# A change to a kernel

A Trainium2 kernel in Tile for eight cores. Each change is traced through the code before it is run; then its result is given, and at the end why.

## The inputs

From the reference program:

~~~python
kernel_name = 'mk_adaln_d1_jaxref_r4_17a8f1'
_drawn_inputs = setup_float32
def setup_float32(seed: int=0):
    np.random.seed(seed)
    _w = jnp.asarray
    def _L0_attn_setup():
        import jax, jax.numpy as jnp
        import numpy as np
        B, S, D_MODEL, D_K = (4, 512, 256, 1)
        D_QKV = D_MODEL * D_K
        MASK_NEG = -9000000000000000.0
        def _scaled_dot_product_attention(q, k, v):
            d_k = k.shape[-1]
            scores = jnp.einsum('bqd,bkd->bqk', q, k) / jnp.sqrt(jnp.float32(d_k))
            scores = jnp.triu(scores, k=0)
            scores = jnp.where(scores == 0, MASK_NEG, scores)
            attn = jax.nn.softmax(scores, axis=-1)
            return jnp.einsum('bqk,bkd->bqd', attn, v)
        key = jax.random.key(0)
        kx, kw = jax.random.split(key)
        x = jax.random.normal(kx, (B, S, D_MODEL), dtype=jnp.float32)
        W = jax.random.normal(kw, (D_MODEL, 3 * D_QKV), dtype=jnp.float32) * (1.0 / np.sqrt(D_MODEL))
        return {'x': x, 'W': W}
    _L0_attn_in = _L0_attn_setup()
    def _L0_ffn_setup():
        import jax, jax.numpy as jnp
        import numpy as np
        TOP_K = 2
        key = jax.random.key(0)
        k1, k2, k3, k4, k5 = jax.random.split(key, 5)
        B, S, D, F, E = (2, 256, 256, 512, 8)
        return {'x': jax.random.normal(k1, (B, S, D), dtype=jnp.float32), 'router_kernel_DE': jax.random.normal(k2, (D, E), dtype=jnp.float32) * 0.02, 'kernel_gating_EDF': jax.random.normal(k3, (E, D, F), dtype=jnp.float32) * 0.02, 'kernel_up_EDF': jax.random.normal(k4, (E, D, F), dtype=jnp.float32) * 0.02, 'kernel_down_EFD': jax.random.normal(k5, (E, F, D), dtype=jnp.float32) * 0.02}
    _L0_ffn_in = _L0_ffn_setup()
    _L0_c = _w((lambda *s: np.random.randn(*s).astype(np.float32) * 0.05)(4, 256))
    _L0_wmod = _w((lambda *s: np.random.randn(*s).astype(np.float32) * 0.05)(256, 6 * 256) * 256 ** (-0.5))
    _d = {'L0_attn_x': _L0_attn_in['x'], 'L0_attn_W': _L0_attn_in['W'], 'L0_ffn_router_kernel_DE': _L0_ffn_in['router_kernel_DE'], 'L0_ffn_kernel_gating_EDF': _L0_ffn_in['kernel_gating_EDF'], 'L0_ffn_kernel_up_EDF': _L0_ffn_in['kernel_up_EDF'], 'L0_ffn_kernel_down_EFD': _L0_ffn_in['kernel_down_EFD'], 'L0_c': _L0_c, 'L0_wmod': _L0_wmod}
    _x0 = _d['L0_attn_x']
    _d['L0_attn_x'] = jax.random.normal(jax.random.fold_in(jax.random.key(0), 1), (4, 1024, 256), dtype=_x0.dtype)
    del _x0
    return _d
def setup_float32(seed=0):
    import zlib
    import numpy as np
    out = dict(_drawn_inputs(seed))
    spreads = {}
    factors = {'L0_ffn_router_kernel_DE': 8.0,
     'L0_ffn_kernel_gating_EDF': 8.0,
     'L0_ffn_kernel_up_EDF': 8.0,
     'L0_ffn_kernel_down_EFD': 8.0}
    for name, (base, spread) in spreads.items():
        noise = np.random.default_rng([zlib.crc32(name.encode()), seed]).standard_normal(out[name].shape)
        drawn = base * np.exp(spread * noise) if base else spread * noise
        out[name] = jnp.asarray(drawn.astype(out[name].dtype))
    for name, factor in factors.items():
        out[name] = (out[name] * factor).astype(out[name].dtype)
    return out
def setup_inputs():
    return {k: jnp.asarray(v).astype(jnp.bfloat16) for k, v in setup_float32(0).items()}
~~~

## The kernel

This version passes the check below.

~~~python
import concourse.bass as bass
import concourse.tile as tile
from concourse import mybir
from concourse.masks import make_identity
BF = mybir.dt.bfloat16
F32 = mybir.dt.float32
U32 = mybir.dt.uint32
ALU = mybir.AluOpType
ACT = mybir.ActivationFunctionType
AX = mybir.AxisListType
NEG = -9.0e15
CAP = 96
def input_shard_spec():
    return {
        "L0_attn_x": (("core_a", "core_b"), None, None),
        "L0_c": (("core_a", "core_b"), None),
    }
def kernel(tc, ins, outs):
    nc = tc.nc
    x = ins["L0_attn_x"]
    W = ins["L0_attn_W"]
    R = ins["L0_ffn_router_kernel_DE"]
    Kg = ins["L0_ffn_kernel_gating_EDF"]
    Ku = ins["L0_ffn_kernel_up_EDF"]
    Kd = ins["L0_ffn_kernel_down_EFD"]
    cin = ins["L0_c"]
    Wm = ins["L0_wmod"]
    out = outs[0]
    pid = nc.partition_id()
    half = pid % 2
    ET = mybir.EngineType
    with (
        tc.sbuf_pool(name="const", bufs=1) as cp,
        tc.sbuf_pool(name="work", bufs=2) as wp,
        tc.psum_pool(name="ps", bufs=3) as pp,
        tc.psum_pool(name="ps2", bufs=2) as pp2,
        tc.psum_pool(name="ps3", bufs=1) as pp3,
    ):
        xk = cp.tile([128, 4, 2, 256], BF, name="xk")
        xv = x[0].rearrange("(t p two) d -> p t two d", p=128, two=2)
        cT = cp.tile([128, 2], BF, name="cT")
        Wmt = cp.tile([128, 2, 1536], BF, name="Wmt")
        Wmv = Wm.rearrange("(t p) f -> p t f", p=128)
        Wt = cp.tile([128, 2, 768], BF, name="Wt")
        Wv_ = W.rearrange("(t p) f -> p t f", p=128)
        nc.sync.dma_start(out=xk[:, 2:4], in_=xv[:, 2:4])
        with nc.allow_non_contiguous_dma(reason="small column load"):
            nc.scalar.dma_start(out=cT[:], in_=cin[0].rearrange("(t p) -> p t", p=128))
        nc.sync.dma_start(out=Wt[:, :, 0:512], in_=Wv_[:, :, 0:512])
        nc.sync.dma_start(out=Wmt[:, :, 0:512], in_=Wmv[:, :, 0:512])
        nc.sync.dma_start(out=xk[:, 0:2], in_=xv[:, 0:2])
        nc.sync.dma_start(out=Wmt[:, :, 512:768], in_=Wmv[:, :, 512:768])
        nc.sync.dma_start(out=Wt[:, :, 512:768], in_=Wv_[:, :, 512:768])
        nc.sync.dma_start(out=Wmt[:, :, 768:1536], in_=Wmv[:, :, 768:1536])
        Rt = cp.tile([128, 2, 8], BF, name="Rt")
        nc.sync.dma_start(out=Rt[:], in_=R.rearrange("(t p) e -> p t e", p=128))
        Kgt = cp.tile([128, 8, 2, 512], BF, name="Kgt")
        Kut = cp.tile([128, 8, 2, 512], BF, name="Kut")
        Kdt = cp.tile([128, 8, 4, 256], BF, name="Kdt")
        for e in range(8):
            nc.sync.dma_start(out=Kgt[:, e], in_=Kg[e].rearrange("(t p) f -> p t f", p=128))
            nc.sync.dma_start(out=Kut[:, e], in_=Ku[e].rearrange("(t p) f -> p t f", p=128))
            nc.sync.dma_start(out=Kdt[:, e], in_=Kd[e].rearrange("(t p) f -> p t f", p=128))
        nc.scalar.preload_act_table_set("natural_log_exp_and_others")
        eps = cp.tile([128, 1], F32, name="eps")
        nc.vector.memset(eps[:], 1e-5)
        ident = cp.tile([128, 128], BF, name="ident")
        make_identity(nc, ident[:])
        tri = cp.tile([128, 130], BF, name="tri")
        nc.gpsimd.memset(tri[:], 0.0)
        nc.gpsimd.affine_select(
            out=tri[:], in_=tri[:], pattern=[[1, 130]], compare_op=ALU.is_ge,
            fill=NEG, base=-1, channel_multiplier=-1,
        )
        identf = cp.tile([128, 128], F32, name="identf")
        make_identity(nc, identf[:])
        cumL = cp.tile([128, 128], BF, name="cumL")
        nc.gpsimd.memset(cumL[:], 1.0)
        nc.gpsimd.affine_select(
            out=cumL[:], in_=cumL[:], pattern=[[1, 128]], compare_op=ALU.is_gt,
            fill=0.0, base=0, channel_multiplier=-1,
        )
        onesb = cp.tile([128, 128], BF, name="onesb")
        nc.gpsimd.memset(onesb[:], 1.0)
        io8 = cp.tile([128, 8], F32, name="io8")
        nc.gpsimd.iota(io8[:], pattern=[[1, 8]], base=0, channel_multiplier=0, allow_small_or_imprecise_dtypes=True)
        ioS = cp.tile([128, CAP, 8], BF, name="ioS")
        nc.gpsimd.iota(ioS[:], pattern=[[1, CAP], [0, 8]], base=1, channel_multiplier=0, allow_small_or_imprecise_dtypes=True)
        nhalf = cp.tile([128, 8], F32, name="nhalf")
        nc.gpsimd.memset(nhalf[:], -0.5)
        ecst = cp.tile([128, 16], F32, name="ecst")
        nc.gpsimd.memset(ecst[:], 2.718281828459045)
        sc = cp.tile([128, 2], F32, name="sc")
        scb = cp.tile([128, 2], BF, name="scb")
        scB = cp.tile([128, 2, 128], BF, name="scB")
        modc = cp.tile([128, 8], F32, name="modc")
        SA, CA, SB, CB = 0, 2, 4, 6
        def mod_cols(pair, gs):
            ps = pp.tile([128, 512], F32, name="modc_ps", tag="mm")
            for m, g in enumerate(gs):
                for dt in range(2):
                    for kt in range(2):
                        nc.tensor.matmul(
                            ps[:, m * 2 + dt : m * 2 + dt + 1],
                            lhsT=Wmt[:, kt, g * 256 + dt * 128 : g * 256 + dt * 128 + 128],
                            rhs=scb[:, kt : kt + 1], start=(kt == 0), stop=(kt == 1),
                        )
            o = pair * 4
            nc.vector.tensor_copy(out=modc[:, o : o + 2], in_=ps[:, 0:2])
            nc.vector.tensor_scalar_add(modc[:, o + 2 : o + 4], ps[:, 2:4], 1.0)
        st1 = cp.tile([128, 4, 6], F32, name="st1")
        rs1 = cp.tile([128, 4, 2], F32, name="rs1")
        n1 = cp.tile([128, 4, 2, 256], BF, name="n1")
        nT = cp.tile([128, 2, 4, 256], BF, name="nT")
        def bn1(t):
            nc.vector.bn_stats(out=st1[:, t], in_=xk[:, t].rearrange("p j d -> p d j"))
        def rstd1(t0):
            sv6 = st1[:, t0 : t0 + 2].rearrange("p t (j k) -> p t j k", k=3)
            nc.scalar.activation(out=rs1[:, t0 : t0 + 2], in_=sv6[:, :, :, 2], func=ACT.Ln, bias=eps[:], scale=1.0 / 256)
            nc.scalar.activation(out=rs1[:, t0 : t0 + 2], in_=rs1[:, t0 : t0 + 2], func=ACT.Exp, scale=-0.5)
        def norm1(t):
            for j in range(2):
                nc.vector.tensor_scalar(out=n1[:, t, j], in0=xk[:, t, j], scalar1=st1[:, t, 3 * j + 1 : 3 * j + 2],
                                        scalar2=rs1[:, t, j : j + 1], op0=ALU.subtract, op1=ALU.mult)
        def nT_pe(g):
            tps = []
            for dt in range(2):
                tp = pp.tile([128, 512], BF, name="tp", tag="mm")
                for jj in range(4):
                    nc.tensor.transpose(tp[:, jj * 128 : jj * 128 + 128],
                                        n1[:, 2 * g + jj // 2, jj % 2, dt * 128 : dt * 128 + 128], ident[:])
                tps.append(tp)
            return tps
        def nT_ev(g, tps):
            for dt in range(2):
                dst = nT[:, dt, 2 * g : 2 * g + 2].rearrange("p a b -> p (a b)")
                if dt == 0:
                    nc.scalar.copy(out=dst, in_=tps[dt][:])
                else:
                    nc.vector.tensor_copy(out=dst, in_=tps[dt][:])
        wT = cp.tile([128, 2, 2, 256], BF, name="wT")
        cas = cp.tile([128, 2], F32, name="cas")
        sab = cp.tile([128, 2], BF, name="sab")
        M1 = cp.tile([128, 2, 256], BF, name="M1")
        q0 = cp.tile([128, 2], BF, name="q0")
        g0c = cp.tile([128, 2], F32, name="g0c")
        GT = cp.tile([128, 2, 4, 128], BF, name="GT")
        mask = cp.tile([128, 256], BF, name="mask")
        def G_pe(g):
            gps = pp.tile([128, 512], F32, name="gps", tag="mm")
            for d2 in range(2):
                for d1 in range(2):
                    nc.tensor.matmul(gps[:, d2 * 256 : d2 * 256 + 256], lhsT=M1[:, d1, d2 * 128 : d2 * 128 + 128],
                                     rhs=nT[:, d1, 2 * g : 2 * g + 2, bass.ds(half * 128, 128)],
                                     start=(d1 == 0), stop=(d1 == 1))
            return gps
        def G_ev(g, gps):
            for d2 in range(2):
                dst = GT[:, d2, 2 * g : 2 * g + 2].rearrange("p a b -> p (a b)")
                src = gps[:, d2 * 256 : d2 * 256 + 256]
                if d2 == 0:
                    nc.scalar.activation(out=dst, in_=src, func=ACT.Identity, scale=modc[:, CA + d2 : CA + d2 + 1],
                                         bias=g0c[:, d2 : d2 + 1])
                else:
                    nc.vector.tensor_scalar(out=dst, in0=src, scalar1=modc[:, CA + d2 : CA + d2 + 1],
                                            scalar2=g0c[:, d2 : d2 + 1], op0=ALU.mult, op1=ALU.add)
        gab = cp.tile([128, 512], F32, name="gab")
        gw = cp.tile([128, 256], F32, name="gw")
        def gate_pe(g):
            gp = pp.tile([128, 512], F32, name="gp", tag="mm")
            for kt in range(2):
                nc.tensor.matmul(gp[:, 0:256], lhsT=scB[:, kt], rhs=Wmt[:, kt, g * 256 : g * 256 + 256],
                                 start=(kt == 0), stop=(kt == 1))
            return gp
        def gate_ev(k, gp):
            dst = gab[:, k * 256 : k * 256 + 256]
            nc.vector.tensor_scalar(out=gw[:], in0=gp[:, 0:256], scalar1=0.0, scalar2=-1.0e30, op0=ALU.is_lt, op1=ALU.mult)
            nc.vector.scalar_tensor_tensor(out=gw[:], in0=gp[:, 0:256], scalar=0.25, in1=gw[:], op0=ALU.max, op1=ALU.add)
            nc.vector.scalar_tensor_tensor(out=dst, in0=gp[:, 0:256], scalar=-0.25, in1=gw[:], op0=ALU.min, op1=ALU.max)
        Wv = cp.tile([128, 2, 256], BF, name="Wv")
        sv = cp.tile([128, 256], F32, name="sv")
        xr = cp.tile([128, 4, 256], F32, name="xr")
        saB = cp.tile([128, 2, 128], BF, name="saB")
        Rf = cp.tile([128, 2, 8], F32, name="Rf")
        Rc = cp.tile([128, 2, 8], F32, name="Rc")
        bR = cp.tile([128, 8], F32, name="bR")
        sbB = cp.tile([128, 2, 128], F32, name="sbB")
        o256 = cp.tile([128, 128], F32, name="o256")
        nc.gpsimd.memset(o256[:], 1.0 / 256.0)
        def sv_pe():
            sv_ps = pp.tile([128, 512], F32, name="sv_ps", tag="mm")
            for dt in range(2):
                nc.tensor.matmul(sv_ps[:, 0:256], lhsT=saB[:, dt], rhs=Wt[:, dt, 512:768], start=(dt == 0), stop=(dt == 1))
            return sv_ps
        def sv_ev(sv_ps):
            nc.vector.tensor_tensor(out=sv[:], in0=sv_ps[:, 0:256], in1=gab[:, 0:256], op=ALU.mult)
            for t in (2, 3, 0, 1):
                nc.gpsimd.tensor_tensor(out=xr[:, t], in0=xk[:, t, bass.ds(half, 1), :].squeeze(1), in1=sv[:], op=ALU.add)
        def Wv_ev():
            for dt in range(2):
                nc.vector.scalar_tensor_tensor(out=Wv[:, dt], in0=Wt[:, dt, 512:768], scalar=modc[:, CA + dt : CA + dt + 1],
                                               in1=gab[:, 0:256], op0=ALU.mult, op1=ALU.mult)
        def router_pool():
            nc.gpsimd.tensor_copy(out=Rf[:], in_=Rt[:])
            nc.gpsimd.tensor_tensor(out=Rc[:], in0=Rf[:], in1=modc[:, CB : CB + 2].unsqueeze(2).to_broadcast([128, 2, 8]),
                                    op=ALU.mult)
            nc.gpsimd.tensor_copy(out=sbB[:], in_=modc[:, SB : SB + 2].unsqueeze(2).to_broadcast([128, 2, 128]))
        def router_pe():
            r_ps = pp.tile([128, 512], F32, name="r_ps", tag="mm")
            for dt in range(2):
                nc.tensor.matmul(r_ps[:, 0:8], lhsT=o256[:], rhs=Rc[:, dt], start=(dt == 0), stop=(dt == 1))
            for dt in range(2):
                nc.tensor.matmul(r_ps[:, 8:16], lhsT=sbB[:, dt], rhs=Rf[:, dt], start=(dt == 0), stop=(dt == 1))
            nc.vector.tensor_tensor(out=Rc[:], in0=Rc[:], in1=r_ps[:, 0:8].unsqueeze(1).to_broadcast([128, 2, 8]),
                                    op=ALU.subtract)
            nc.vector.tensor_copy(out=bR[:], in_=r_ps[:, 8:16])
        PT = cp.tile([128, 8, 512], BF, name="PT")
        rsum = cp.tile([128, 4], F32, name="rsum")
        x2 = cp.tile([128, 4, 256], F32, name="x2")
        UT = cp.tile([128, 2, 512], BF, name="UT")
        nTf = nT[:].rearrange("p a t k -> p a (t k)")
        def S_pe(t):
            nk = 1024 - 256 * t
            S = pp2.tile([128, 1024], F32, name="S", tag="S")
            for c0 in range(0, nk, 512):
                cw = min(512, nk - c0)
                for kt in range(2):
                    nc.tensor.matmul(S[:, c0 : c0 + cw], lhsT=GT[:, kt, t],
                                     rhs=nTf[:, kt, 256 * t + c0 : 256 * t + c0 + cw],
                                     start=(kt == 0), stop=(kt == 1 and c0 > 0))
                if c0 == 0:
                    nc.tensor.matmul(S[:, 0:256], lhsT=ident[:], rhs=mask[:], start=False, stop=True)
            return S
        def S_max(t, S):
            nk = 1024 - 256 * t
            nm = wp.tile([128, 1], F32, name="nm", bufs=4)
            nc.vector.tensor_reduce(out=nm[:], in_=S[:, 0:nk], axis=AX.X, op=ALU.max, negate=True)
            return nm
        def S_exp(t, S, nm):
            nk = 1024 - 256 * t
            P = wp.tile([128, 1024], BF, name="P")
            sm = wp.tile([128, 1], F32, name="sm", bufs=4)
            nc.scalar.activation(out=P[:, 0:nk], in_=S[:, 0:nk], func=ACT.Exp, bias=nm[:], scale=1.0, accum_out=sm[:])
            return P, sm
        def PT_pe(t, P, j0):
            nk = 1024 - 256 * t
            jn = min(4, nk // 128 - j0)
            tp = pp.tile([128, 512], BF, name="tpP", tag="mm")
            for jj in range(jn):
                nc.tensor.transpose(tp[:, jj * 128 : jj * 128 + 128], P[:, (j0 + jj) * 128 : (j0 + jj) * 128 + 128], ident[:])
            return tp, jn
        def PT_ev(t, j0, r, eng):
            tp, jn = r
            o = PT[:, 2 * t + j0 : 2 * t + j0 + jn, t * 128 : t * 128 + 128]
            i = tp[:, 0 : jn * 128].rearrange("p (a b) -> p a b", b=128)
            if eng == "v":
                nc.vector.tensor_copy(out=o, in_=i)
            else:
                nc.scalar.copy(out=o, in_=i)
        def rsum_ev(t, sm):
            nc.vector.reciprocal(rsum[:, t : t + 1], sm[:])
        def U_pe(g):
            ups = pp.tile([128, 512], F32, name="ups", tag="mm")
            js = [j for j in range(7, 4 * g + 1, -1)] + [4 * g + 1, 4 * g]
            for dt in range(2):
                for i, j in enumerate(js):
                    w = 256 if j >= 4 * g + 2 else 128
                    nc.tensor.matmul(ups[:, dt * 256 : dt * 256 + w], lhsT=n1[:, j // 2, j % 2, dt * 128 : dt * 128 + 128],
                                     rhs=PT[:, j, 256 * g : 256 * g + w], start=(i == 0), stop=(i == len(js) - 1))
            return ups
        def U_ev(g, ups):
            nc.scalar.copy(out=UT[:, 0, 256 * g : 256 * g + 256], in_=ups[:, 0:256])
            nc.vector.tensor_copy(out=UT[:, 1, 256 * g : 256 * g + 256], in_=ups[:, 256:512])
        def O_pe(g):
            ops = pp.tile([128, 512], F32, name="ops", tag="mm")
            for i in range(2):
                t = 2 * g + i
                for dt in range(2):
                    nc.tensor.matmul(ops[:, i * 256 : i * 256 + 256], lhsT=UT[:, dt, t * 128 : t * 128 + 128],
                                     rhs=Wv[:, dt], start=(dt == 0), stop=(dt == 1))
            return ops
        def O_ev(g, ops):
            for i in range(2):
                t = 2 * g + i
                nc.vector.scalar_tensor_tensor(out=x2[:, t], in0=ops[:, i * 256 : i * 256 + 256],
                                               scalar=rsum[:, t : t + 1], in1=xr[:, t], op0=ALU.mult, op1=ALU.add)
        st = {}
        def route(g, on_act):
            x2g = x2[:, 2 * g : 2 * g + 2]
            xT = cp.tile([128, 2, 256], F32, name=f"xT_{g}")
            tps = []
            for dt in range(2):
                tp = pp.tile([128, 512], F32, name="tp2", tag="mm")
                for i in range(2):
                    nc.tensor.transpose(tp[:, i * 128 : i * 128 + 128], x2[:, 2 * g + i, dt * 128 : dt * 128 + 128], identf[:])
                tps.append(tp)
            s6 = cp.tile([128, 6], F32, name=f"s6_{g}")
            nc.vector.bn_stats(out=s6[:], in_=x2g.rearrange("p j d -> p d j"))
            rs = cp.tile([128, 2], F32, name=f"rs_{g}")
            var = s6[:].rearrange("p (j k) -> p j k", k=3)[:, :, 2]
            if not on_act:
                nc.vector.tensor_scalar(out=rs[:], in0=var, scalar1=1.0 / 256, scalar2=1e-5, op0=ALU.mult, op1=ALU.add)
                nc.gpsimd.tensor_tensor(out=rs[:], in0=rs[:], in1=nhalf[:, 0:2], op=ALU.pow)
            nc.scalar.copy(out=xT[:, 0], in_=tps[0][:, 0:256])
            nc.vector.tensor_copy(out=xT[:, 1], in_=tps[1][:, 0:256])
            if on_act:
                nc.scalar.activation(out=rs[:], in_=var, func=ACT.Ln, bias=eps[:], scale=1.0 / 256)
                nc.scalar.activation(out=rs[:], in_=rs[:], func=ACT.Exp, scale=-0.5)
            yield 0
            lg_ps = pp.tile([128, 512], F32, name="lg_ps", tag="mm")
            for i in range(2):
                for dt in range(2):
                    nc.tensor.matmul(lg_ps[:, i * 8 : i * 8 + 8], lhsT=xT[:, dt, i * 128 : i * 128 + 128], rhs=Rc[:, dt],
                                     start=(dt == 0), stop=(dt == 1))
            lg = cp.tile([128, 2, 8], F32, name=f"lg_{g}")
            mx = cp.tile([128, 2, 8], F32, name=f"mx_{g}")
            ix = cp.tile([128, 2, 8], U32, name=f"ix_{g}")
            for i in range(2):
                nc.vector.scalar_tensor_tensor(out=lg[:, i], in0=lg_ps[:, i * 8 : i * 8 + 8], scalar=rs[:, i : i + 1],
                                               in1=bR[:], op0=ALU.mult, op1=ALU.add)
            for i in range(2):
                nc.vector.max(out=mx[:, i], in_=lg[:, i])
            for i in range(2):
                nc.vector.max_index(out=ix[:, i], in_max=mx[:, i], in_values=lg[:, i])
            oh = cp.tile([128, 2, 2, 8], BF, name=f"oh_{g}")
            nc.vector.tensor_tensor(out=oh[:], in0=io8[:].unsqueeze(1).unsqueeze(1).to_broadcast([128, 2, 2, 8]),
                                    in1=ix[:, :, 0:2].unsqueeze(3).to_broadcast([128, 2, 2, 8]), op=ALU.is_equal)
            mk = cp.tile([128, 2, 8], BF, name=f"mk_{g}")
            nc.vector.tensor_tensor(out=mk[:], in0=oh[:, :, 0], in1=oh[:, :, 1], op=ALU.add)
            dl = cp.tile([128, 2, 8], F32, name=f"dl_{g}")
            nc.vector.tensor_tensor(out=dl[:], in0=mx[:], in1=mx[:, :, 0:1].to_broadcast([128, 2, 8]), op=ALU.subtract)
            pe = cp.tile([128, 2, 8], F32, name=f"pe_{g}")
            if on_act:
                nc.scalar.activation(out=pe[:], in_=dl[:], func=ACT.Exp)
            else:
                nc.gpsimd.tensor_tensor(out=pe[:].rearrange("p a b -> p (a b)"), in0=ecst[:],
                                        in1=dl[:].rearrange("p a b -> p (a b)"), op=ALU.pow)
            n2b = cp.tile([128, 2, 256], BF, name=f"n2b_{g}")
            for i in range(2):
                nc.vector.tensor_scalar(out=n2b[:, i], in0=x2[:, 2 * g + i], scalar1=s6[:, 3 * i + 1 : 3 * i + 2],
                                        scalar2=rs[:, i : i + 1], op0=ALU.subtract, op1=ALU.mult)
            yield 1
            pos = pp.tile([128, 512], F32, name="pos", tag="mm")
            nc.tensor.matmul(pos[:, 0:8], lhsT=cumL[:], rhs=mk[:, 0], start=True, stop=True)
            nc.tensor.matmul(pos[:, 8:16], lhsT=onesb[:], rhs=mk[:, 0], start=True, stop=False)
            nc.tensor.matmul(pos[:, 8:16], lhsT=cumL[:], rhs=mk[:, 1], start=False, stop=True)
            selv = cp.tile([128, 2, 8], BF, name=f"selv_{g}")
            nc.vector.scalar_tensor_tensor(out=selv[:].rearrange("p a b -> p (a b)"), in0=pos[:, 0:16], scalar=1.0,
                                           in1=mk[:].rearrange("p a b -> p (a b)"), op0=ALU.add, op1=ALU.mult)
            sel = cp.tile([128, 2, CAP, 8], BF, name=f"sel_{g}")
            for i in range(2):
                nc.vector.tensor_tensor(out=sel[:, i], in0=ioS[:],
                                        in1=selv[:, i].unsqueeze(1).to_broadcast([128, CAP, 8]), op=ALU.is_equal)
            yield 2
            XT = cp.tile([128, 2, 8, CAP], BF, name=f"XT_{g}")
            for eh in range(2):
                for dt in range(2):
                    xp = pp.tile([128, 512], F32, name="xp", tag="mm")
                    for i in range(2):
                        nc.tensor.matmul(xp[:, 0 : 4 * CAP], lhsT=n2b[:, i, dt * 128 : dt * 128 + 128],
                                         rhs=sel[:, i, :, 4 * eh : 4 * eh + 4].rearrange("p s e -> p e s"),
                                         start=(i == 0), stop=(i == 1))
                    dst = XT[:, dt, 4 * eh : 4 * eh + 4].rearrange("p a b -> p (a b)")
                    if dt == 0:
                        nc.scalar.activation(out=dst, in_=xp[:, 0 : 4 * CAP], func=ACT.Identity,
                                             scale=modc[:, CB + dt : CB + dt + 1], bias=modc[:, SB + dt : SB + dt + 1])
                    else:
                        nc.vector.tensor_scalar(out=dst, in0=xp[:, 0 : 4 * CAP], scalar1=modc[:, CB + dt : CB + dt + 1],
                                                scalar2=modc[:, SB + dt : SB + dt + 1], op0=ALU.mult, op1=ALU.add)
            dp = cp.tile([128, 2], F32, name=f"dp_{g}")
            ps = cp.tile([128, 2], F32, name=f"ps_{g}")
            nc.vector.tensor_reduce(out=ps[:], in_=pe[:], axis=AX.X, op=ALU.add)
            nc.vector.reciprocal(ps[:], ps[:])
            nc.vector.tensor_tensor(out=dp[:], in0=pe[:, :, 1], in1=pe[:, :, 0], op=ALU.subtract)
            nc.vector.tensor_tensor(out=dp[:], in0=dp[:], in1=ps[:], op=ALU.mult)
            if on_act:
                nc.scalar.activation(out=dp[:], in_=dp[:], func=ACT.Exp)
            else:
                nc.gpsimd.tensor_tensor(out=dp[:], in0=ecst[:, 0:2], in1=dp[:], op=ALU.pow)
            yield 3
            w12 = cp.tile([128, 2, 2], F32, name=f"w12_{g}")
            nc.vector.tensor_scalar_add(ps[:], dp[:], 1.0)
            nc.vector.reciprocal(w12[:, :, 0], ps[:])
            nc.vector.tensor_tensor(out=w12[:, :, 1], in0=w12[:, :, 0], in1=dp[:], op=ALU.mult)
            wt = cp.tile([128, 2, 8], BF, name=f"wt_{g}")
            wv = cp.tile([128, 2, 2, 8], F32, name=f"wv_{g}")
            nc.vector.tensor_tensor(out=wv[:], in0=oh[:], in1=w12[:].unsqueeze(3).to_broadcast([128, 2, 2, 8]), op=ALU.mult)
            nc.vector.tensor_tensor(out=wt[:], in0=wv[:, :, 0], in1=wv[:, :, 1], op=ALU.add)
            sT = cp.tile([CAP, 8, 2, 128], BF, name=f"sT_{g}")
            for eq in range(2):
                tp = pp.tile([CAP, 4, 2, 128], BF, name="tpS", tag="mm")
                for e in range(4):
                    for i in range(2):
                        nc.tensor.transpose(tp[:, e, i], sel[:, i, :, 4 * eq + e], ident[:])
                nc.vector.tensor_copy(out=sT[:, 4 * eq : 4 * eq + 4], in_=tp[:])
            ws_ps = pp.tile([128, 512], F32, name="ws_ps", tag="mm")
            for e in range(8):
                for i in range(2):
                    nc.tensor.matmul(ws_ps[0:CAP, e : e + 1], lhsT=sel[:, i, :, e], rhs=wt[:, i, e : e + 1],
                                     start=(i == 0), stop=(i == 1))
            ws = cp.tile([CAP, 8], F32, name=f"ws_{g}")
            nc.vector.tensor_copy(out=ws[:], in_=ws_ps[0:CAP, 0:8])
            st[g] = (XT, sT, ws)
            yield 4
        ob = cp.tile([128, 2, 2, 256], BF, name="ob")
        accs = {}
        def up_proj(g, e):
            XT = st[g][0]
            gu = pp2.tile([128, 2, 512], F32, name="gu", tag="S")
            for m, K in ((0, Kgt), (1, Kut)):
                for f in range(4):
                    for dt in range(2):
                        nc.tensor.matmul(gu[:, m, f * CAP : f * CAP + CAP], lhsT=K[:, e, dt, f * 128 : f * 128 + 128],
                                         rhs=XT[:, dt, e], start=(dt == 0), stop=(dt == 1))
            sg = wp.tile([128, 4 * CAP], BF, name="sg", bufs=3)
            nc.scalar.activation(out=sg[:], in_=gu[:, 0, 0 : 4 * CAP], func=ACT.Silu)
            fu = wp.tile([128, 4, CAP], BF, name="fu", bufs=3)
            nc.vector.tensor_tensor(out=fu[:].rearrange("p a b -> p (a b)"), in0=sg[:], in1=gu[:, 1, 0 : 4 * CAP], op=ALU.mult)
            return fu
        def down_proj(g, e, fu):
            ws = st[g][2]
            yp = pp.tile([128, 512], F32, name="yp", tag="mm")
            for f in range(4):
                nc.tensor.matmul(yp[0:CAP, 0:256], lhsT=fu[:, f], rhs=Kdt[:, e, f], start=(f == 0), stop=(f == 3))
            ys = wp.tile([CAP, 256], BF, name="ys", bufs=3)
            nc.vector.scalar_tensor_tensor(out=ys[:], in0=yp[0:CAP, 0:256], scalar=ws[:, e : e + 1],
                                           in1=gab[0:CAP, 256:512], op0=ALU.mult, op1=ALU.mult)
            return ys
        def scatter(g, e, ys):
            sT = st[g][1]
            if e == 0:
                accs[g] = pp3.tile([128, 512], F32, name="acc", tag="acc")
            acc = accs[g]
            for i in range(2):
                nc.tensor.matmul(acc[:, i * 256 : i * 256 + 256], lhsT=sT[:, e, i], rhs=ys[:],
                                 start=(e == 0 and i == 0), stop=(e == 7 and i == 1), skip_group_check=True)
        every = [cp.tile([128, 8, 512], BF, name=f"every{g}") for g in range(2)]
        def finish_group(g):
            nc.vector.tensor_tensor(out=ob[:, g].rearrange("p a b -> p (a b)"), in0=accs[g][:],
                                    in1=x2[:, 2 * g : 2 * g + 2].rearrange("p a b -> p (a b)"), op=ALU.add)
        def send(g):
            with tc.collective(replica_groups=[list(range(8))], shared_outs=[every[g][:]], sems=1) as cc:
                (recv,) = cc.sems
                inc = cc.remote_dma_broadcast_einops(
                    every[g][:], ob[:, g].rearrange("p a b -> p (a b)"), remote_sem=recv, repeat="R p f -> S p R f")
                cc.wait_inc(recv, inc, acquire=[every[g][:]])
            for b in range(4):
                ov = out[b].rearrange("(t r two) d -> r two t d", r=128, two=2)
                for hh in range(2):
                    eng = nc.sync if hh == 0 or g == 1 else nc.scalar
                    eng.dma_start(out=ov[:, hh, 2 * g : 2 * g + 2],
                                  in_=every[g][:, 2 * b + hh].rearrange("p (t d) -> p t d", t=2))
        with tc.manual_schedule(engines={ET.PE, ET.DVE, ET.Activation}):
            wpss = []
            for w in range(2):
                wps = pp.tile([128, 512], BF, name="wps", tag="mm")
                for ft in range(2):
                    for dt in range(2):
                        nc.tensor.transpose(
                            wps[:, ft * 256 + dt * 128 : ft * 256 + dt * 128 + 128],
                            Wt[:, dt, w * 256 + ft * 128 : w * 256 + ft * 128 + 128], ident[:],
                        )
                wpss.append(wps)
            nc.scalar.activation(out=sc[:], in_=cT[:], func=ACT.Exp, scale=-1.0)
            bn1(3)
            nc.vector.tensor_scalar_add(sc[:], sc[:], 1.0)
            bn1(2)
            nc.vector.reciprocal(sc[:], sc[:])
            nc.vector.tensor_tensor(out=scb[:], in0=sc[:], in1=cT[:], op=ALU.mult)
            nc.vector.tensor_copy(out=scB[:], in_=scb[:].unsqueeze(2).to_broadcast([128, 2, 128]))
            rstd1(2)
            norm1(3)
            for w in range(2):
                nc.scalar.copy(out=wT[:, w].rearrange("p a b -> p (a b)"), in_=wpss[w][:])
            norm1(2)
            mod_cols(0, (0, 1))
            nc.vector.tensor_scalar_mul(cas[:], modc[:, CA : CA + 2], 1.0 / 16.0)
            nc.vector.tensor_copy(out=sab[:], in_=modc[:, SA : SA + 2])
            M_ps = pp.tile([128, 512], F32, name="M_ps", tag="mm")
            for dt in range(2):
                for ft in range(2):
                    nc.tensor.matmul(
                        M_ps[:, dt * 256 : dt * 256 + 256],
                        lhsT=wT[:, 0, ft, dt * 128 : dt * 128 + 128], rhs=wT[:, 1, ft, :],
                        start=(ft == 0), stop=(ft == 1),
                    )
            tps = nT_pe(1)
            q_ps = pp2.tile([128, 1024], F32, name="q_ps", tag="S")
            for ft in range(2):
                for dt in range(2):
                    nc.tensor.matmul(q_ps[:, ft : ft + 1], lhsT=Wt[:, dt, ft * 128 : ft * 128 + 128], rhs=sab[:, dt : dt + 1],
                                     start=(dt == 0), stop=(dt == 1))
            for dt in range(2):
                nc.scalar.activation(out=M1[:, dt], in_=M_ps[:, dt * 256 : dt * 256 + 256], func=ACT.Copy,
                                     scale=cas[:, dt : dt + 1])
            nc.vector.tensor_copy(out=saB[:], in_=sab[:].unsqueeze(2).to_broadcast([128, 2, 128]))
            nc.vector.tensor_copy(out=mask[:, 0:128], in_=tri[:, bass.ds(1 - half, 128)])
            nc.vector.tensor_copy(out=mask[:, 128:256], in_=tri[:, 1:129])
            nT_ev(1, tps)
            nc.vector.tensor_scalar_mul(q0[:], q_ps[:, 0:2], 1.0 / 16.0)
            for d2 in range(2):
                for ft in range(2):
                    nc.tensor.matmul(q_ps[:, 512 + d2 : 512 + d2 + 1], lhsT=wT[:, 1, ft, d2 * 128 : d2 * 128 + 128],
                                     rhs=q0[:, ft : ft + 1], start=(ft == 0), stop=(ft == 1))
            gps1 = G_pe(1)
            bn1(1)
            nc.vector.tensor_tensor(out=g0c[:], in0=q_ps[:, 512:514], in1=modc[:, CA : CA + 2], op=ALU.mult)
            bn1(0)
            gp = gate_pe(2)
            G_ev(1, gps1)
            rstd1(0)
            S3 = S_pe(3)
            S2 = S_pe(2)
            svp = sv_pe()
            gate_ev(0, gp)
            nm3 = S_max(3, S3)
            P3, sm3 = S_exp(3, S3, nm3)
            nm2 = S_max(2, S2)
            P2, sm2 = S_exp(2, S2, nm2)
            norm1(1)
            pt3 = PT_pe(3, P3, 0)
            PT_ev(3, 0, pt3, "v")
            norm1(0)
            pt2 = PT_pe(2, P2, 0)
            rsum_ev(3, sm3)
            sv_ev(svp)
            PT_ev(2, 0, pt2, "v")
            rsum_ev(2, sm2)
            tps = nT_pe(0)
            Wv_ev()
            ups1 = U_pe(1)
            U_ev(1, ups1)
            nT_ev(0, tps)
            ops1 = O_pe(1)
            gps0 = G_pe(0)
            O_ev(1, ops1)
            G_ev(0, gps0)
            r1 = route(1, True)
            mod_cols(1, (3, 4))
            router_pool()
            next(r1)
            S1 = S_pe(1)
            router_pe()
            next(r1)
            S0 = S_pe(0)
            nm1 = S_max(1, S1)
            P1, sm1 = S_exp(1, S1, nm1)
            next(r1)
            nm0 = S_max(0, S0)
            P0, sm0 = S_exp(0, S0, nm0)
            pa = PT_pe(1, P1, 0)
            pb = PT_pe(1, P1, 4)
            PT_ev(1, 0, pa, "v")
            PT_ev(1, 4, pb, "v")
            rsum_ev(1, sm1)
            next(r1)
            pa = PT_pe(0, P0, 0)
            PT_ev(0, 0, pa, "v")
            pb = PT_pe(0, P0, 4)
            PT_ev(0, 4, pb, "v")
            rsum_ev(0, sm0)
            next(r1)
            tasks = [(g, e) for g in (1, 0) for e in range(8)]
            fus, yss = {}, {}
            r0 = route(0, False)
            hold = {}
            def side(s):
                if s == 0:
                    hold["u"] = U_pe(0)
                    U_ev(0, hold["u"])
                    gate_ev(1, gate_pe(5))
                elif s == 1:
                    O_ev(0, O_pe(0))
                elif s in (2, 3, 4, 5, 6):
                    next(r0)
            for s in range(18):
                if s < 16:
                    fus[s] = up_proj(*tasks[s], )
                if 1 <= s < 17:
                    yss[s - 1] = down_proj(*tasks[s - 1], fus.pop(s - 1))
                if s >= 2:
                    scatter(*tasks[s - 2], yss.pop(s - 2))
                if s == 9:
                    finish_group(1)
                side(s)
            finish_group(0)
        send(1)
        send(0)
~~~

## The check

Each version is built for the chip and then run in the instruction-level simulator with its race detector on. The run must end, and the outputs must be finite and agree with the reference within bounds. A version can fail by a data race, a semaphore race, a deadlock, NaN or inf, wrong values, a read of memory that it has not written, or a refusal by the build. The simulator fills memory that was never written with NaN and refuses most reads of bytes that still belong to an earlier tile. Tile gives a tile its slot at its first write; tiles of one tag take their slots in the order in which the code first writes them, while other ready work may be reordered; a deadlock over slots is found when the kernel is built.

## Change 1, to the kernel above

~~~diff
--- before.py
+++ after.py
@@ -62,6 +62,8 @@
             nc.sync.dma_start(out=Kut[:, e], in_=Ku[e].rearrange("(t p) f -> p t f", p=128))
             nc.sync.dma_start(out=Kdt[:, e], in_=Kd[e].rearrange("(t p) f -> p t f", p=128))
         nc.scalar.preload_act_table_set("natural_log_exp_and_others")
+        wz = cp.tile([128, 512], BF, name="wz")
+        nc.vector.memset(wz[:], 0.0)
         eps = cp.tile([128, 1], F32, name="eps")
         nc.vector.memset(eps[:], 1e-5)
         ident = cp.tile([128, 128], BF, name="ident")
@@ -84,8 +86,8 @@
         nc.gpsimd.memset(onesb[:], 1.0)
         io8 = cp.tile([128, 8], F32, name="io8")
         nc.gpsimd.iota(io8[:], pattern=[[1, 8]], base=0, channel_multiplier=0, allow_small_or_imprecise_dtypes=True)
-        ioS = cp.tile([128, CAP, 8], BF, name="ioS")
-        nc.gpsimd.iota(ioS[:], pattern=[[1, CAP], [0, 8]], base=1, channel_multiplier=0, allow_small_or_imprecise_dtypes=True)
+        ioS = cp.tile([128, CAP], BF, name="ioS")
+        nc.gpsimd.iota(ioS[:], pattern=[[1, CAP]], base=1, channel_multiplier=0, allow_small_or_imprecise_dtypes=True)
         nhalf = cp.tile([128, 8], F32, name="nhalf")
         nc.gpsimd.memset(nhalf[:], -0.5)
         ecst = cp.tile([128, 16], F32, name="ecst")
@@ -96,7 +98,7 @@
         modc = cp.tile([128, 8], F32, name="modc")
         SA, CA, SB, CB = 0, 2, 4, 6
         def mod_cols(pair, gs):
-            ps = pp.tile([128, 512], F32, name="modc_ps", tag="mm")
+            ps = pp3.tile([128, 512], F32, name="modc_ps", tag="acc")
             for m, g in enumerate(gs):
                 for dt in range(2):
                     for kt in range(2):
@@ -147,17 +149,19 @@
         GT = cp.tile([128, 2, 4, 128], BF, name="GT")
         mask = cp.tile([128, 256], BF, name="mask")
         def G_pe(g):
-            gps = pp.tile([128, 512], F32, name="gps", tag="mm")
+            gps = []
             for d2 in range(2):
+                gp = pp.tile([128, 512], F32, name="gps", tag="mm")
                 for d1 in range(2):
-                    nc.tensor.matmul(gps[:, d2 * 256 : d2 * 256 + 256], lhsT=M1[:, d1, d2 * 128 : d2 * 128 + 128],
+                    nc.tensor.matmul(gp[:, 0:256], lhsT=M1[:, d1, d2 * 128 : d2 * 128 + 128],
                                      rhs=nT[:, d1, 2 * g : 2 * g + 2, bass.ds(half * 128, 128)],
                                      start=(d1 == 0), stop=(d1 == 1))
+                gps.append(gp)
             return gps
         def G_ev(g, gps):
             for d2 in range(2):
                 dst = GT[:, d2, 2 * g : 2 * g + 2].rearrange("p a b -> p (a b)")
-                src = gps[:, d2 * 256 : d2 * 256 + 256]
+                src = gps[d2][:, 0:256]
                 if d2 == 0:
                     nc.scalar.activation(out=dst, in_=src, func=ACT.Identity, scale=modc[:, CA + d2 : CA + d2 + 1],
                                          bias=g0c[:, d2 : d2 + 1])
@@ -167,7 +171,7 @@
         gab = cp.tile([128, 512], F32, name="gab")
         gw = cp.tile([128, 256], F32, name="gw")
         def gate_pe(g):
-            gp = pp.tile([128, 512], F32, name="gp", tag="mm")
+            gp = pp3.tile([128, 512], F32, name="gp", tag="acc")
             for kt in range(2):
                 nc.tensor.matmul(gp[:, 0:256], lhsT=scB[:, kt], rhs=Wmt[:, kt, g * 256 : g * 256 + 256],
                                  start=(kt == 0), stop=(kt == 1))
@@ -188,7 +192,7 @@
         o256 = cp.tile([128, 128], F32, name="o256")
         nc.gpsimd.memset(o256[:], 1.0 / 256.0)
         def sv_pe():
-            sv_ps = pp.tile([128, 512], F32, name="sv_ps", tag="mm")
+            sv_ps = pp3.tile([128, 512], F32, name="sv_ps", tag="acc")
             for dt in range(2):
                 nc.tensor.matmul(sv_ps[:, 0:256], lhsT=saB[:, dt], rhs=Wt[:, dt, 512:768], start=(dt == 0), stop=(dt == 1))
             return sv_ps
@@ -206,7 +210,7 @@
                                     op=ALU.mult)
             nc.gpsimd.tensor_copy(out=sbB[:], in_=modc[:, SB : SB + 2].unsqueeze(2).to_broadcast([128, 2, 128]))
         def router_pe():
-            r_ps = pp.tile([128, 512], F32, name="r_ps", tag="mm")
+            r_ps = pp3.tile([128, 512], F32, name="r_ps", tag="acc")
             for dt in range(2):
                 nc.tensor.matmul(r_ps[:, 0:8], lhsT=o256[:], rhs=Rc[:, dt], start=(dt == 0), stop=(dt == 1))
             for dt in range(2):
@@ -260,17 +264,19 @@
         def rsum_ev(t, sm):
             nc.vector.reciprocal(rsum[:, t : t + 1], sm[:])
         def U_pe(g):
-            ups = pp.tile([128, 512], F32, name="ups", tag="mm")
+            ups = []
             js = [j for j in range(7, 4 * g + 1, -1)] + [4 * g + 1, 4 * g]
             for dt in range(2):
+                up = pp.tile([128, 512], F32, name="ups", tag="mm")
                 for i, j in enumerate(js):
                     w = 256 if j >= 4 * g + 2 else 128
-                    nc.tensor.matmul(ups[:, dt * 256 : dt * 256 + w], lhsT=n1[:, j // 2, j % 2, dt * 128 : dt * 128 + 128],
+                    nc.tensor.matmul(up[:, 0:w], lhsT=n1[:, j // 2, j % 2, dt * 128 : dt * 128 + 128],
                                      rhs=PT[:, j, 256 * g : 256 * g + w], start=(i == 0), stop=(i == len(js) - 1))
+                ups.append(up)
             return ups
         def U_ev(g, ups):
-            nc.scalar.copy(out=UT[:, 0, 256 * g : 256 * g + 256], in_=ups[:, 0:256])
-            nc.vector.tensor_copy(out=UT[:, 1, 256 * g : 256 * g + 256], in_=ups[:, 256:512])
+            nc.scalar.copy(out=UT[:, 0, 256 * g : 256 * g + 256], in_=ups[0][:, 0:256])
+            nc.vector.tensor_copy(out=UT[:, 1, 256 * g : 256 * g + 256], in_=ups[1][:, 0:256])
         def O_pe(g):
             ops = pp.tile([128, 512], F32, name="ops", tag="mm")
             for i in range(2):
@@ -344,13 +350,18 @@
             nc.tensor.matmul(pos[:, 0:8], lhsT=cumL[:], rhs=mk[:, 0], start=True, stop=True)
             nc.tensor.matmul(pos[:, 8:16], lhsT=onesb[:], rhs=mk[:, 0], start=True, stop=False)
             nc.tensor.matmul(pos[:, 8:16], lhsT=cumL[:], rhs=mk[:, 1], start=False, stop=True)
-            selv = cp.tile([128, 2, 8], BF, name=f"selv_{g}")
-            nc.vector.scalar_tensor_tensor(out=selv[:].rearrange("p a b -> p (a b)"), in0=pos[:, 0:16], scalar=1.0,
-                                           in1=mk[:].rearrange("p a b -> p (a b)"), op0=ALU.add, op1=ALU.mult)
-            sel = cp.tile([128, 2, CAP, 8], BF, name=f"sel_{g}")
-            for i in range(2):
-                nc.vector.tensor_tensor(out=sel[:, i], in0=ioS[:],
-                                        in1=selv[:, i].unsqueeze(1).to_broadcast([128, CAP, 8]), op=ALU.is_equal)
+            selv = cp.tile([128, 2, 8, 2], BF, name=f"selv_{g}")
+            nc.vector.scalar_tensor_tensor(out=selv[:].rearrange("p a b c -> p (a b) c"),
+                                           in0=pos[:, 0:16].unsqueeze(2).to_broadcast([128, 16, 2]), scalar=1.0,
+                                           in1=mk[:].rearrange("p a b -> p (a b)").unsqueeze(2).to_broadcast([128, 16, 2]),
+                                           op0=ALU.add, op1=ALU.mult)
+            sel = cp.tile([128, 2, 8, CAP], BF, name=f"sel_{g}")
+            for eh in range(2):
+                for i in range(2):
+                    nc.vector.tensor_tensor(
+                        out=sel[:, i, 4 * eh : 4 * eh + 4].rearrange("p e (s two) -> p e s two", two=2),
+                        in0=ioS[:].rearrange("p (s two) -> p s two", two=2).unsqueeze(1).to_broadcast([128, 4, CAP // 2, 2]),
+                        in1=selv[:, i, 4 * eh : 4 * eh + 4].unsqueeze(2).to_broadcast([128, 4, CAP // 2, 2]), op=ALU.is_equal)
             yield 2
             XT = cp.tile([128, 2, 8, CAP], BF, name=f"XT_{g}")
             for eh in range(2):
@@ -358,7 +369,7 @@
                     xp = pp.tile([128, 512], F32, name="xp", tag="mm")
                     for i in range(2):
                         nc.tensor.matmul(xp[:, 0 : 4 * CAP], lhsT=n2b[:, i, dt * 128 : dt * 128 + 128],
-                                         rhs=sel[:, i, :, 4 * eh : 4 * eh + 4].rearrange("p s e -> p e s"),
+                                         rhs=sel[:, i, 4 * eh : 4 * eh + 4],
                                          start=(i == 0), stop=(i == 1))
                     dst = XT[:, dt, 4 * eh : 4 * eh + 4].rearrange("p a b -> p (a b)")
                     if dt == 0:
@@ -391,12 +402,12 @@
                 tp = pp.tile([CAP, 4, 2, 128], BF, name="tpS", tag="mm")
                 for e in range(4):
                     for i in range(2):
-                        nc.tensor.transpose(tp[:, e, i], sel[:, i, :, 4 * eq + e], ident[:])
+                        nc.tensor.transpose(tp[:, e, i], sel[:, i, 4 * eq + e], ident[:])
                 nc.vector.tensor_copy(out=sT[:, 4 * eq : 4 * eq + 4], in_=tp[:])
             ws_ps = pp.tile([128, 512], F32, name="ws_ps", tag="mm")
             for e in range(8):
                 for i in range(2):
-                    nc.tensor.matmul(ws_ps[0:CAP, e : e + 1], lhsT=sel[:, i, :, e], rhs=wt[:, i, e : e + 1],
+                    nc.tensor.matmul(ws_ps[0:CAP, e : e + 1], lhsT=sel[:, i, e], rhs=wt[:, i, e : e + 1],
                                      start=(i == 0), stop=(i == 1))
             ws = cp.tile([CAP, 8], F32, name=f"ws_{g}")
             nc.vector.tensor_copy(out=ws[:], in_=ws_ps[0:CAP, 0:8])
@@ -450,7 +461,12 @@
                     eng = nc.sync if hh == 0 or g == 1 else nc.scalar
                     eng.dma_start(out=ov[:, hh, 2 * g : 2 * g + 2],
                                   in_=every[g][:, 2 * b + hh].rearrange("p (t d) -> p t d", t=2))
+        def spin(n, cols=512):
+            wps = pp3.tile([128, 512], F32, name="spin", tag="acc")
+            for _ in range(n):
+                nc.tensor.matmul(wps[:, 0:cols], lhsT=wz[:, 0:128], rhs=wz[:, 0:cols], start=True, stop=True)
         with tc.manual_schedule(engines={ET.PE, ET.DVE, ET.Activation}):
+            spin(8)
             wpss = []
             for w in range(2):
                 wps = pp.tile([128, 512], BF, name="wps", tag="mm")
@@ -474,6 +490,7 @@
                 nc.scalar.copy(out=wT[:, w].rearrange("p a b -> p (a b)"), in_=wpss[w][:])
             norm1(2)
             mod_cols(0, (0, 1))
+            spin(2)
             nc.vector.tensor_scalar_mul(cas[:], modc[:, CA : CA + 2], 1.0 / 16.0)
             nc.vector.tensor_copy(out=sab[:], in_=modc[:, SA : SA + 2])
             M_ps = pp.tile([128, 512], F32, name="M_ps", tag="mm")
@@ -485,7 +502,7 @@
                         start=(ft == 0), stop=(ft == 1),
                     )
             tps = nT_pe(1)
-            q_ps = pp2.tile([128, 1024], F32, name="q_ps", tag="S")
+            q_ps = pp3.tile([128, 512], F32, name="q_ps", tag="acc")
             for ft in range(2):
                 for dt in range(2):
                     nc.tensor.matmul(q_ps[:, ft : ft + 1], lhsT=Wt[:, dt, ft * 128 : ft * 128 + 128], rhs=sab[:, dt : dt + 1],
@@ -493,73 +510,74 @@
             for dt in range(2):
                 nc.scalar.activation(out=M1[:, dt], in_=M_ps[:, dt * 256 : dt * 256 + 256], func=ACT.Copy,
                                      scale=cas[:, dt : dt + 1])
-            nc.vector.tensor_copy(out=saB[:], in_=sab[:].unsqueeze(2).to_broadcast([128, 2, 128]))
-            nc.vector.tensor_copy(out=mask[:, 0:128], in_=tri[:, bass.ds(1 - half, 128)])
-            nc.vector.tensor_copy(out=mask[:, 128:256], in_=tri[:, 1:129])
             nT_ev(1, tps)
             nc.vector.tensor_scalar_mul(q0[:], q_ps[:, 0:2], 1.0 / 16.0)
             for d2 in range(2):
                 for ft in range(2):
-                    nc.tensor.matmul(q_ps[:, 512 + d2 : 512 + d2 + 1], lhsT=wT[:, 1, ft, d2 * 128 : d2 * 128 + 128],
+                    nc.tensor.matmul(q_ps[:, 8 + d2 : 9 + d2], lhsT=wT[:, 1, ft, d2 * 128 : d2 * 128 + 128],
                                      rhs=q0[:, ft : ft + 1], start=(ft == 0), stop=(ft == 1))
             gps1 = G_pe(1)
-            bn1(1)
-            nc.vector.tensor_tensor(out=g0c[:], in0=q_ps[:, 512:514], in1=modc[:, CA : CA + 2], op=ALU.mult)
-            bn1(0)
+            nc.vector.tensor_copy(out=mask[:, 0:128], in_=tri[:, bass.ds(1 - half, 128)])
+            nc.vector.tensor_copy(out=mask[:, 128:256], in_=tri[:, 1:129])
+            nc.vector.tensor_copy(out=saB[:], in_=sab[:].unsqueeze(2).to_broadcast([128, 2, 128]))
+            nc.vector.tensor_tensor(out=g0c[:], in0=q_ps[:, 8:10], in1=modc[:, CA : CA + 2], op=ALU.mult)
             gp = gate_pe(2)
             G_ev(1, gps1)
-            rstd1(0)
             S3 = S_pe(3)
             S2 = S_pe(2)
+            gate_ev(0, gp)
             svp = sv_pe()
-            gate_ev(0, gp)
             nm3 = S_max(3, S3)
             P3, sm3 = S_exp(3, S3, nm3)
             nm2 = S_max(2, S2)
             P2, sm2 = S_exp(2, S2, nm2)
-            norm1(1)
+            Wv_ev()
             pt3 = PT_pe(3, P3, 0)
             PT_ev(3, 0, pt3, "v")
-            norm1(0)
+            sv_ev(svp)
+            mod_cols(1, (3, 4))
+            router_pool()
             pt2 = PT_pe(2, P2, 0)
+            PT_ev(2, 0, pt2, "v")
             rsum_ev(3, sm3)
-            sv_ev(svp)
-            PT_ev(2, 0, pt2, "v")
             rsum_ev(2, sm2)
-            tps = nT_pe(0)
-            Wv_ev()
+            bn1(1)
             ups1 = U_pe(1)
             U_ev(1, ups1)
+            router_pe()
+            ops1 = O_pe(1)
+            bn1(0)
+            rstd1(0)
+            O_ev(1, ops1)
+            r1 = route(1, True)
+            next(r1)
+            norm1(1)
+            next(r1)
+            norm1(0)
+            tps = nT_pe(0)
+            next(r1)
             nT_ev(0, tps)
-            ops1 = O_pe(1)
+            next(r1)
             gps0 = G_pe(0)
-            O_ev(1, ops1)
             G_ev(0, gps0)
-            r1 = route(1, True)
-            mod_cols(1, (3, 4))
-            router_pool()
-            next(r1)
             S1 = S_pe(1)
-            router_pe()
-            next(r1)
-            S0 = S_pe(0)
             nm1 = S_max(1, S1)
             P1, sm1 = S_exp(1, S1, nm1)
-            next(r1)
+            S0 = S_pe(0)
             nm0 = S_max(0, S0)
             P0, sm0 = S_exp(0, S0, nm0)
+            next(r1)
             pa = PT_pe(1, P1, 0)
             pb = PT_pe(1, P1, 4)
             PT_ev(1, 0, pa, "v")
             PT_ev(1, 4, pb, "v")
             rsum_ev(1, sm1)
-            next(r1)
             pa = PT_pe(0, P0, 0)
             PT_ev(0, 0, pa, "v")
             pb = PT_pe(0, P0, 4)
             PT_ev(0, 4, pb, "v")
             rsum_ev(0, sm0)
-            next(r1)
+            gate_ev(1, gate_pe(5))
             tasks = [(g, e) for g in (1, 0) for e in range(8)]
             fus, yss = {}, {}
             r0 = route(0, False)
@@ -568,7 +586,6 @@
                 if s == 0:
                     hold["u"] = U_pe(0)
                     U_ev(0, hold["u"])
-                    gate_ev(1, gate_pe(5))
                 elif s == 1:
                     O_ev(0, O_pe(0))
                 elif s in (2, 3, 4, 5, 6):
~~~

### Trace

1. The diff, hunk by hunk.
 - `wz` [128,512] BF is added and zeroed on VectorE.
 - `ioS` shrinks to [128,96].
 - `mod_cols`, `gate_pe`, `sv_pe` and `router_pe` move from tag "mm" (3 slots) to tag "acc" of `pp3` (1 slot).
 - `G_pe` and `U_pe` use two "mm" tiles each, columns 0:256.
 - `selv` becomes [128,2,8,2] and `sel` becomes [128,2,8,CAP]; the `xp`, `tpS` and `ws_ps` readers change index.
 - `spin` adds unread matmuls into "acc".
 - `q_ps` moves from "S" to "acc", and its second pair of columns from 512:514 to 8:10.
 - The manual schedule is reordered: `bn1`, `rstd1`, `norm1`, `Wv_ev`, `mod_cols(1)`, `router_*`, route steps, `gate_ev(1)`.

2. Banks. "mm" is 3 tiles of one bank, "S" is 2 tiles of 4 KiB (2 banks each), "acc" is 1. The sum is 3 + 4 + 1 = 8, unchanged. `q_ps` at [128,512] F32 is exactly one bank. In SBUF, `wz` adds 1024 bytes and `ioS` drops from 1536 to 192, while the two `selv` tiles grow by 32 bytes each before padding, so there is no material growth.

3. Does the single "acc" slot deadlock? PE, DVE and Activation follow code order, so it is enough that each new tile has the previous one's last reader earlier in the code. The sequence is:
 - `spin(8)` has no reader; then `mod_cols(0)`, read by its two DVE copies inside the function.
 - `spin(2)` follows those; then `q_ps`, whose last read is `g0c` (`in0=q_ps[:, 8:10]`), placed before `gp = gate_pe(2)`.
 - `gate_ev(0, gp)` comes before `svp = sv_pe()`; the old order had them reversed, and the diff swaps them.
 - `sv_ev(svp)` comes before `mod_cols(1, (3, 4))`; its one PSUM read is the DVE multiply.
 - `mod_cols(1)` drains itself, `router_pe` drains itself, `gate_ev(1, gate_pe(5))` drains itself.
 - `scatter` first takes "acc" for g=1 at s=2; `finish_group(1)` reads it at s=9, and g=0 takes it at s=10.
 Every release precedes the next claim in code order, which closes it.

4. Could three "mm" slots fall short with the doubled tiles? Early: `wps` ×2 and `M_ps` fill all three. `nT_pe(1)` claims two, freed by the ACT copies of `wpss` placed earlier. `G_pe(1)` claims two: the M_ps slot, freed by the `M1` activations, and one freed by `nT_ev(1)`; both are earlier.
 Middle: `pt3` and `pt2` are each evacuated before `U_pe(1)` claims two. `U_ev` precedes `O_pe(1)`, and `O_ev(1)` precedes `route`.
 Route: `tp2` ×2, copied before `yield 0`; `lg_ps`, read before `yield 1`; then `nT_pe(0)` holds two through the third `next`, where `pos` takes the remaining slot. `nT_ev(0, tps)` comes before the four `xp` tiles, each drained in code order. At most three are live.
 Late: `U_pe(0)` at s=0 holds two, drained before `gate_ev`'s former place and before `yp` at s=1. No cycle arises.

5. "S" tag: S3 and S2 take both slots; S1 needs `S_exp(3)`, S0 needs `S_exp(2)`, and the first `gu` needs `S_exp(1)`, all earlier. `P` has two slots: P1 reuses P3's after `PT_pe(3)`, and P0 reuses P2's after `PT_pe(2)`. These also close.

6. Does any moved reader run before its writer?
 - `U_pe(1)`: js = 7, 6, 5, 4, so it reads `n1` tiles 3 and 2 only, written by `norm1(3)` and `norm1(2)`. The late `norm1(1)` and `norm1(0)` feed `nT_pe(0)` and `U_pe(0)`, both later.
 - `rstd1(0)` reads `st1[:, 0:2]` after `bn1(1)` and `bn1(0)`.
 - `mask` is written after `G_pe(1)` but before `S_pe(3)`; `saB` precedes `sv_pe`.
 - `Wv_ev` follows `gate_ev(0)` and precedes `O_pe(1)`; `xr` from `sv_ev` precedes `O_ev(1)`.
 - `Rc` and `bR` come from `router_pe`, ahead of the second `next(r1)` where `lg_ps` uses them. modc 4:8 is written by `mod_cols(1)` before `router_pool`.
 - `S_pe(1)` reads nT from column 256, completed by `nT_ev(0)`, and `GT` from `G_ev(0)`, both before it.
 - `gab[:, 256:512]` is written before the first `down_proj`.
 All writers come first.

7. `q_ps` in one bank: does the second pair's `start=True` spoil the first? The Trainium skill's PSUM page says a `first_mm` matmul clears bits, not data, over the whole bank in the quadrants written. Columns 0:2 are complete and have been read by DVE, into `q0`, before the matmuls that need `q0` as `rhs`. Each single-column group runs start then stop before the next opens. PE writing while DVE reads is excluded by that same `q0` dependence, and `g0c` waits for columns 8:10. The values hold.

8. `U_pe` accumulation: for g=1 the first matmul, j=7, has w=256 and start; j=6 has 256; j=5 and j=4 add to 0:128. For g=0, j=7..2 have width 256, then 1 and 0 have 128. All of 0:256 is written and `U_ev` reads `ups[0][:, 0:256]` and `ups[1][:, 0:256]`. Likewise `gps[d2][:, 0:256]` is [128,2,128] flattened, matching `dst`.

9. `sel` shapes. `selv` output flattens to [128,16,2]; `pos` and `mk` broadcast to [128,16,2]; one PSUM input only. Then per eh and i, out is [128,4,48,2]; `ioS` as [128,48,2] broadcasts over e; `selv[:, i, 4*eh:4*eh+4]` is [128,4,2] broadcast over 48. Three free dims, as `wv` and its operands already carry. Element (e, s, two) compares slot number 2s+two+1 with selv(e) held twice: the same one-hot as before with axes swapped. Largest positions near 256 round in BF but remain above 96.
 Readers: `rhs=sel[:, i, 4*eh : 4*eh+4]` is [128,4,96], 384 columns in e-then-s order, matching XT. `sel[:, i, 4*eq+e]` and `sel[:, i, e]` are [128,96], giving 96 output partitions. Every element is written, since eh covers 0:4 and 4:8.

10. `spin`: operands `wz[:, 0:128]` and `wz[:, 0:512]` are memset first; output is 512 F32, one bank. Nobody reads the result, and rewriting it stays on TensorE, whose matmuls the tensor-engine page states complete in program order. Zeros cannot make NaN.

11. Forecast: no fault was found. The riskiest new access is `svp` and its successors in the lone "acc" slot; `gate_ev(0, gp)` ahead of `svp = sv_pe()`, and `sv_ev(svp)` ahead of `mod_cols(1, (3, 4))`, close it. A small residue remains for a builder objection to the unread spin tile or the broadcast operands. A pass is expected.

Verdict before the run: it passes the check (chance of passing: 90 in 100).

### Result

The version passed the check.

## Why change 1 passed

A near version deadlocked:

~~~text
concourse.bass_interp.DeadlockException: Deadlock detected!
Tile modc_ps_347 (needed by I-348, InstMatmult from kernel.py::105) is waiting for a slot of tag 'acc' of pool 'ps3' (bufs=1); all of that tag's slots are held by sv_ps_332.
If the tiles on a line above must be live at the same time, raise bufs= for their tag or give some of them another tag.
Core 0, ins I-349, InstMatmult from kernel.py::105 deadlocked waiting for instruction I-348, InstMatmult from kernel.py::105 to start in instruction I-349
Core 0, ins I-350, InstMatmult from kernel.py::105 deadlocked waiting for instruction I-349, InstMatmult from kernel.py::105 to start in instruction I-350
[cut]
~~~

From that version to this one:

~~~diff
--- before.py
+++ after.py
@@ -533,9 +533,9 @@
             P2, sm2 = S_exp(2, S2, nm2)
             Wv_ev()
-            mod_cols(1, (3, 4))
-            router_pool()
             pt3 = PT_pe(3, P3, 0)
             PT_ev(3, 0, pt3, "v")
             sv_ev(svp)
+            mod_cols(1, (3, 4))
+            router_pool()
             pt2 = PT_pe(2, P2, 0)
             PT_ev(2, 0, pt2, "v")
~~~

The place most likely to break was the lone "acc" slot, which `mod_cols`, `gate_pe`, `sv_pe`, `router_pe`, `q_ps` and `spin` now share with `scatter`. PE, DVE and Activation sit in `tc.manual_schedule`, so each keeps code order, and a tile safely takes the slot when the last reader of the tile before it stands earlier in the code. For `svp` that reader is the DVE multiply in `sv_ev(svp)`, `in0=sv_ps[:, 0:256]`. Here `sv_ev(svp)` stands before `mod_cols(1, (3, 4))`, so the release can run and `modc_ps` then gets the slot.

In the near version `mod_cols(1, (3, 4))` stood above `sv_ev(svp)`. Its message names the tiles: `modc_ps_347`, needed by matmul I-348, waits for tag 'acc', "held by sv_ps_332". Queued behind on PE are the transposes of `PT_pe(3, P3, 0)`. On DVE, by code order, the two reads of `ps` inside `mod_cols` stand ahead of `sv_ev(svp)` and wait for those matmuls, so the release can never run; the message's printed part lists only PE. Moving the two lines is the whole difference.

The rule comes from the message and the code's `bufs=1`. In the kernel before the change `sv_ps` and `modc_ps` used "mm" with three slots, and `sv_ev(svp)` came long before `mod_cols(1, (3, 4))`.

On a chip. No chip run of this version is shown, and a pass in the simulator leaves that open.

The trace in hindsight. Step 3 decided it: it walked the "acc" claims and found `sv_ev(svp)` before `mod_cols(1)`, the very order in which the near version differs.

Step 4 is right in "the M_ps slot, freed by the `M1` activations, and one freed by `nT_ev(1)`". Counting first writes on "mm" now that `modc_ps` has left it: two `wps`, `M_ps`, two `tp`. The `tp` tiles take the two `wps` slots, so `G_pe(1)` takes the `M_ps` slot and that of a `tp`, by the releases that the step names. Its "At most three are live" also holds.

Step 9's "Largest positions near 256 round in BF" is false but harmless: no position plus one exceeds 256, BF holds every whole number up to 256 exactly, and values above 96 match no slot.

The pass settles step 11's doubt about the unread spin tile and the broadcast operands.

To carry over. When tiles move to a tag with one slot under a manual schedule, list that tag's claims in code order and check that each tile's last reader stands before the next claim in that order.
